# A change to a kernel

A Trainium2 kernel in raw Bass. Each change is traced through the code before it is run; then its result is given, and at the end why.

## The inputs

From the reference program:

~~~python
kernel_name = 'mk_flamingo_gated_d2_seqx_r8_f5a1db'
~~~

The reference program's inputs, by name, type and shape:

~~~text
x: float32 [2, 256, 512]
ctx_4096: float32 [2, 512, 512]
mask_SxS2_bk0: bool [256, 512]
g_xattn: float32 [2]
g_ffn: float32 [2]
L0_xattn_x1_scale: float32 [1]
L0_xattn_x1_zp: float32 [1]
L0_xattn_x2_scale: float32 [1]
L0_xattn_x2_zp: float32 [1]
L0_ffn_W_base: float32 [512, 512]
L0_ffn_b_base: float32 [512]
L0_ffn_enc0: float32 [32, 512]
L0_ffn_enc1: float32 [8, 512]
L0_ffn_coefs0: float32 [3, 512, 32]
L0_ffn_coefs1: float32 [3, 512, 8]
L0_ffn_mask0: bool [3, 512, 32]
L0_ffn_mask1: bool [3, 512, 8]
L1_xattn_w_q: float32 [512, 512]
L1_xattn_w_k: float32 [128, 512]
L1_xattn_w_v: float32 [128, 512]
L1_xattn_w_out: float32 [512, 512]
L1_ffn_w_gate: float32 [1376, 512]
L1_ffn_w_up: float32 [1376, 512]
L1_ffn_w_down: float32 [512, 1376]
~~~

## The kernel

This version passes the check below. Parts that the changes do not touch are left out, as marked.

~~~python
from contextlib import ExitStack
import numpy as np
import concourse.bass as bass
from concourse import mybir
P = 128
B, SQ, SK, D = 2, 256, 512, 512
NT = B * SQ // P
KT = D // P
NH, DH, NG = 32, 16, 8
HG = NH // NG
ST = SK // P
NTERM = 6
Q_TERMS = ((0, 1, 2), (3, 4), (5,))
NPICK = 2
KS = NTERM * DH
KM = KS + 3
FF = 1376
FT = -(-FF // P)
FCH = ((0, 512), (512, 512), (1024, FF - 1024))
NE, R0, R1 = 3, 32, 8
RR = R0 + R1
VW = 32
NCHUNK = NT * NG
NSC = NCHUNK // 4
ROUND = 12582912.0
HIDE = -(2.0 ** 127)
EPS = 1e-5
RSQRT_SEED = 520464379.0
ROOT_G = -0.5 / (2.0 / 3.0) ** 0.4
F32, BF16, I32, U8, U32 = (mybir.dt.float32, mybir.dt.bfloat16, mybir.dt.int32, mybir.dt.uint8, mybir.dt.uint32)
ALU = mybir.AluOpType
ACT = mybir.ActivationFunctionType
AX = mybir.AxisListType
LN_PARTS = 6
LAG_T = 11
LAG_PV = 25
PREPARATION = [
    ("scalars",), ("products",), ("warm", 0, 1, 60), ("xstats", 0), ("warm", 0, 4, 10), ("ln0", 0, 1), ("ln0", 0, 2), ("ln0", 0, 3),
    ("cquant", 0), ("ln0", 0, 4), ("ln0", 0, 5), ("ln0q", 0), ("adapters",), ("csum", 0), ("q1T", 0), ("r", 0),
    ("p", 0), ("ln1", 0, 0), ("ln1", 0, 1), ("ln1", 0, 2), ("ln1", 0, 3), ("xstats", 1), ("xstats", 2),
    ("xstats", 3), ("ln1", 0, 4), ("ln0", 1, 1), ("vt",), ("vones",), ("ln0", 1, 2), ("ln0", 1, 3),
    ("warm", 0, 0, 42), ("ln0", 1, 4), ("ln0", 1, 5), ("ln0q", 1), ("ln1", 0, 5), ("ln0r", 1), ("pick",),
    ("ln0", 2, 5), ("we",), ("k", 0, 0), ("k", 0, 1), ("k", 0, 2), ("mask",), ("ln0q", 2), ("bias", 0), ("q1T", 1),
    ("k", 0, 3), ("v", 1, 0), ("hT", 0, 1), ("k", 1, 0), ("y0", 0, 0), ("y0", 0, 1), ("ksplit", 0), ("r", 1),
    ("y0", 0, 2), ("y0", 0, 3), ("y0up", 0), ("fabs", 0, 0), ("k", 1, 1), ("ln2", 0, 0), ("k", 1, 2), ("ln2", 0, 1),
    ("v", 1, 1), ("fabs", 0, 1), ("ln2", 0, 2), ("k", 1, 3), ("ln2", 0, 3), ("fabs", 0, 2), ("fabs", 0, 3),
    ("ln2", 0, 4), ("p", 1), ("ln0r", 2), ("ln2", 0, 5), ("fsum", 0), ("fscale", 0),
    ("fround", 0, 0), ("fclamp", 0, 0), ("ln1", 1, 0), ("ln1", 1, 1), ("ln1", 1, 2), ("fround", 0, 1),
    ("fclamp", 0, 1), ("ln1", 1, 3), ("hT", 0, 2), ("warm", 0, 2, 10), ("ln1", 1, 4), ("fround", 0, 2),
    ("fternary", 0, 0), ("fternary", 0, 1), ("ln1", 1, 5), ("q", 0, 0), ("fclamp", 0, 2), ("q1T", 2), ("qsplit", 0),
    ("q", 0, 1), ("q", 0, 2), ("q", 0, 3), ("v", 0, 0), ("bias", 1), ("hT", 1, 1), ("v", 1, 2),
    ("v", 1, 3), ("fround", 0, 3), ("cquant", 1), ("y0", 1, 0), ("y0", 1, 1), ("y0", 1, 2), ("y0", 1, 3),
    ("y0up", 1), ("ln2", 1, 0), ("ln2", 1, 1), ("qpick", 0, 0), ("qpick", 0, 1), ("ln2", 1, 2), ("ln2", 1, 3),
    ("v", 0, 1), ("v", 0, 2), ("ln2", 1, 4), ("v", 0, 3), ("ln2", 1, 5), ("ksplit", 1), ("fclamp", 0, 3),
    ("hT", 1, 2), ("fternary", 0, 2), ("csum", 1), ("r", 2), ("p", 2),
]
FILL = {
    1: [("fternary", 0, 3)], 2: [("q", 1, 0)], 4: [("q", 1, 1)], 5: [("q", 1, 2), ("ln0", 3, 5)], 6: [("ln0q", 3)],
    9: [("vcopy", 0), ("vcopy", 1)], 10: [("q", 1, 3)], 11: [("ln0r", 3)], 12: [("ln1", 2, 0)],
    13: [("ln1", 2, 1), ("warm", 0, 3, 10)], 14: [("q1T", 3)], 16: [("r", 3)], 17: [("fload", 1)],
    19: [("ln1", 2, 2)], 24: [("ln1", 2, 3), ("ln1", 2, 4), ("qsplit", 1)], 25: [("ln1", 2, 5)],
    26: [("p", 3), ("fabs", 1, 0)], 27: [("bias", 2), ("fabs", 1, 1)], 28: [("hT", 2, 1), ("keepT",)],
    30: [("fabs", 1, 2), ("y0", 2, 0), ("y0", 2, 1), ("fabs", 1, 3), ("y0", 2, 2), ("y0", 2, 3)],
    32: [("y0up", 2), ("fsum", 1)], 38: [("fscale", 1), ("fround", 1, 0)],
# ... lines 65 to 68 left out
    49: [("ln1", 3, 1), ("aT", 0, 1), ("y1", 0, 0), ("ln1", 3, 2), ("y1", 0, 1)],
    50: [("fclamp", 1, 3), ("y1", 0, 2), ("fternary", 1, 3)], 51: [("ln1", 3, 3), ("y1", 0, 3), ("y1up", 0)],
    52: [("ln1", 3, 4)], 53: [("hT", 2, 2)], 54: [("q", 2, 0), ("q", 2, 1)], 55: [("q", 2, 2), ("fload", 2)],
    56: [("q", 2, 3), ("ln1", 3, 5), ("qsplit", 2)],
    58: [("fabs", 2, 0), ("ln3", 0, 0), ("bias", 3), ("ln3", 0, 1), ("ln3", 0, 2), ("hT", 3, 1)],
    59: [("ln3", 0, 3), ("ln3", 0, 4), ("ln3", 0, 5), ("ln3", 0, 6)],
    60: [("fabs", 2, 1), ("y0", 3, 0), ("fabs", 2, 2)], 61: [("y0", 3, 1)],
# ... lines 76 to 79 left out
    77: [("ffactors", 0), ("ln2", 3, 5)], 78: [("gu", 0, 1, 1), ("oT", 3)],
    80: [("hT", 3, 2), ("gu", 0, 2, 0), ("fclamp", 2, 0)], 81: [("fclamp", 2, 1), ("hidden", 0, 1)],
    82: [("q", 3, 0), ("q", 3, 1), ("fround", 2, 3), ("aT", 1, 0)], 83: [("aT", 1, 1)],
    84: [("y1", 1, 0), ("q", 3, 2), ("q", 3, 3), ("gu", 0, 2, 1), ("qsplit", 3), ("y1", 1, 1)],
    86: [("y1", 1, 2), ("y1", 1, 3), ("y1up", 1)], 89: [("hidden", 0, 2), ("ln3", 1, 0)],
    90: [("ln3", 1, 1), ("fternary", 2, 0)], 91: [("fclamp", 2, 2), ("fq", 0, 0), ("fq", 0, 1)], 94: [("oT", 4)],
    99: [("fclamp", 2, 3)], 104: [("fternary", 2, 1), ("fternary", 2, 2)], 105: [("fq", 0, 2), ("fq", 0, 3)],
# ... lines 87 to 109 left out
}
CLAMPED = (2,)
S_BANKS, T_BANKS = 3, 2
KEEP_FROM = 8
KEEP_ST = (0, 2)
def by_keep(c, s):
    return c >= KEEP_FROM and s in KEEP_ST
def blocks(t):
    return ((0, 4), (4, 8), (8, FT)) if t == NT - 1 else ((0, 8), (8, FT))
def schedule():
    s = list(PREPARATION)
    steps = 4 * NCHUNK
    for j in range(max(FILL) + 1):
        if 0 <= j < steps:
            s.append(("s", j))
        if 4 <= j < steps + 4:
            if j % 4 < 2:
                s.append(("maxsplit", j // 4 - 1, j % 4))
        if (j - LAG_T + 1) % 4 == 0 and 0 <= (j - LAG_T + 1) // 4 < NCHUNK:
            s.append(("m", (j - LAG_T + 1) // 4))
        if 0 <= j - LAG_T < steps:
            s.append(("t", (j - LAG_T) // 4, (j - LAG_T) % 4))
            if by_keep((j - LAG_T) // 4, (j - LAG_T) % 4):
# ... lines 133 to 142 left out
def drain_stage(use):
    kind = use[0]
    other = {"k": "ksplit", "q": "qsplit", "v": "vcopy", "y0": "y0up", "y1": "y1up", "y2": "y2up", "o": "oev"}
    if kind in other:
        return (other[kind],) + use[1:]
    return {"we": ("we",), "g": ("gu",) + use[1:] + (0,), "u": ("hidden",) + use[1:]}.get(kind, use)
def psum_uses(stages):
# ... lines 150 to 153 left out
    def take(use, now, banks):
        drained_at = at[drain_stage(use)]
        if now < at[("s", 0)] < drained_at:
            banks = late if drained_at < at[("t", 0, 0)] else late[T_BANKS:]
        i = min(banks, key=lambda b: busy_until[b])
        if busy_until[i] >= now and spare and banks is pool:
            i = min(spare, key=lambda b: busy_until[b])
        assert busy_until[i] < now or use[0] == "we", f"no bank is free for {use}"
        where[use] = (i, count[i])
        count[i] += 1
        busy_until[i] = at[drain_stage(use)]
    for now, stage in enumerate(stages):
        kind = stage[0]
# ... lines 167 to 170 left out
        elif kind == "t":
            spare = []
            take(stage, now, [S_BANKS + (ST * stage[1] + stage[2]) % T_BANKS])
        elif kind == "m":
            take(stage, now, pool)
        elif kind == "pv" and stage[2] == 0:
            take(("o", stage[1]), now, pool)
        elif kind == "tail":
# ... lines 179 to 184 left out
        elif kind in ("k", "v", "q", "y0", "y1", "y2"):
            if stage[2] == 0:
                take(stage[:2], now, pool)
        elif kind in ("warm", "vt", "csum", "q1T", "r", "p", "hT", "oT", "aT", "f1T", "f2T", "fscale", "qpick", "keepT"):
            take(stage, now, pool)
    return where
def gated_blocks_kernel(nc, x_in, ctx_in, ctxT_in, mask_in, scalars_in, wT_in, bias_in, enc_in, coef_in,
                        cmask_in, dft_in, wqT_in, wkvT_in, woT_in, wg_in, wu_in, wd_in, out):
    SCHEDULE = schedule()
    USE = psum_uses(SCHEDULE)
    ctx = ExitStack()
    with ctx:
        def sb(name, shape, dt):
            return ctx.enter_context(nc.sbuf_tensor(name, shape, dt))
        def sem(name):
            return ctx.enter_context(nc.semaphore(name))
        bank = [ctx.enter_context(nc.psum_tensor(f"bank{i}", [P, 512], F32)) for i in range(8)]
# ... lines 202 to 205 left out
        wT = sb("wT", [P, KT, D], F32)
        wqT = sb("wqT", [P, KT, D], F32)
        woT = sb("woT", [P, KT, D], F32)
        vp = sb("vp", [P, B * ST, NG, VW], F32)
        kst = sb("kst", [P, B, NG, SK], BF16)
        qst = sb("qst", [P, 2, NH, P], BF16)
        maskb = sb("maskb", [P, SQ // P, SK], BF16)
        ident_f = sb("ident_f", [P, P], F32)
        ident_b = sb("ident_b", [P, HG, P], BF16)
        ones_f = sb("ones_f", [P, P], F32)
        ones_b = sb("ones_b", [P, P], BF16)
        bias = sb("bias", [P, D], F32)
        tern = [sb(f"ternary{i}", [P, n], BF16) for i, n in enumerate((KT * FF, KT * FF, FT * D))]
        stage_w = sb("stage_w", [P, FT * D], F32)
        big = sb("big", [P, 4 * ST * 512], F32)
        ctx_n = big[:, 0:B * KT * D].rearrange("p (b k n) -> p b k n", b=B, k=KT)
        ctx_T = big[:, B * KT * D:2 * B * KT * D].rearrange("p (b k n) -> p b k n", b=B, k=KT)
        pt = big[:, :].rearrange("p (g s n) -> p g s n", g=4, s=ST)
        hid = sb("hid", [P, KT * D + 64], F32)
        dft = hid[:, 0:KT * D].rearrange("p (k n) -> p k n", k=KT)
# ... lines 226 to 229 left out
        wkvT = mixed[:, :].rearrange("p (w k n) -> p w k n", w=2, k=KT)
# ... lines 231 to 234 left out
        hT = sb("hT", [P, KT, P], F32)
# ... lines 236 to 239 left out
        q1, q1T = hq, hqT
# ... lines 241 to 249 left out
        minus = junk[0:KM - KS, 0:1, :]
        early = qst[:, 1, :, :].rearrange("p a b -> p (a b)").bitcast(F32)
        enc = early[:, 0:D]
        vt_sb = early[:, D:2 * D]
        coef = early[:, 2 * D:2 * D + KT * NE * RR].rearrange("p (k e r) -> p k e r", k=KT, e=NE)
        coef_rows = coef.rearrange("p k e r -> p k (e r)")
        cmask = early[:, 3 * D:3 * D + KT * NE * RR // 4].bitcast(U8).rearrange("p (k e r) -> p k e r", k=KT, e=NE)
        mask_u8 = early[:, 3 * D + P:3 * D + P + SQ // P * SK // 4].bitcast(U8).rearrange("p (a s) -> p a s", s=SK)
# ... lines 258 to 262 left out
        RS1, RS2, ZC1, ZC2, ALPHA, NAZ1, NAZ2, KZZ, WPROD, WDT, WOUT = range(11)
        rowt = sb("rowt", [P, 1], F32)
        unround = sb("unround", [P, 2], F32)
        mx = sb("mx", [P, 3, 3, HG], F32)
        mx_top = mx[:, :, :, :].rearrange("p c k h -> p (c k h)").bitcast(BF16).rearrange(
            "p (c k h two) -> p c k h two", c=3, k=3, two=2)[:, :, :, :, 1]
        rec = sb("rec", [P, HG, 4], F32)
        fs = sb("fs", [P, 2, 12], F32)
        wsum = sb("wsum", [P, 3, 4], F32)
# ... lines 272 to 274 left out
        q_dram = [nc.dram_tensor(f"q_parts{t}", (3, DH, NH * P), BF16, kind="Internal").ap() for t in range(NT)]
        k_dram = [nc.dram_tensor(f"k_parts{b}", (3, DH, NG * SK), BF16, kind="Internal").ap() for b in range(B)]
        ld_x = [sem(f"x_loaded{t}") for t in range(NT)]
        ld_scal, ld_dft, ld_coef, ld_wT, ld_wq, ld_wkv, ld_wo, ld_mask, ld_bias = (
            sem(n + "_loaded") for n in ("scalars", "dft", "coefs", "wT", "wq", "wkv", "wo", "mask", "bias"))
        ld_enc = sem("enc_loaded")
        enc_cleared = sem("enc_cleared")
        ld_ctx0 = [sem(f"ctx0_loaded{k}") for k in range(KT)]
        ld_ctx1 = sem("ctx1_loaded")
        ld_ctxT0 = [sem(f"ctxT0_loaded{k}") for k in range(KT)]
        ld_ctxT1 = sem("ctxT1_loaded")
        ld_ffn = [sem(f"ffn_loaded{w}") for w in range(3)]
        parts_stored = [sem(f"parts_stored{i}") for i in range(3)]
        k_stacked = [sem(f"k_stacked{b}") for b in range(B)]
        q_stacked = [sem(f"q_stacked{t}") for t in range(NT)]
        out_stored = sem("out_stored")
        consts_ready = sem("consts_ready")
        ones_ready = sem("ones_ready")
        vones_ready = sem("vones_ready")
        minus_ready = sem("minus_ready")
        kones_ready = sem("kones_ready")
# ... lines 296 to 318 left out
        part2_ready = sem("part2_ready")
        part3_ready = sem("part3_ready")
        max_halved = sem("max_halved")
        max_split = sem("max_split")
        pv_done = sem("pv_done")
        hq_ready = sem("hq_ready")
        gate_squared = sem("gate_squared")
        hid_q_ready = sem("hid_q_ready")
# ... lines 327 to 333 left out
        pool_step = sem("pool_step")
        def free_bank(pe, use):
            i, before = USE[use]
            if before:
                pe.wait_ge(drained[i], before)
            return bank[i]
        def bank_at(pe, use, k):
            return free_bank(pe, use) if k == 0 else bank[USE[use][0]]
        def fill(use):
            return filled[USE[use][0]]
        def drain(use):
            return drained[USE[use][0]]
        def wait_filled(eng, use):
            i, before = USE[use]
            eng.wait_ge(filled[i], before + 1)
            return bank[i]
        def wait_drained(eng, use):
            i, before = USE[use]
            eng.wait_ge(drained[i], before + 1)
        def tb(t):
            return t // (SQ // P), t % (SQ // P)
        WFF = ((wg_in, KT * FF), (wu_in, KT * FF), (wd_in, FT * D))
        def piece(w, i):
            n = WFF[w][1] // 4
            return slice(i * n, (i + 1) * n)
        HT_ORDER = [s for s in SCHEDULE if s[0] == "hT"]
        HT_READER = {s: (("y0", s[1]) if s[2] == 1 else ("q", s[1])) for s in HT_ORDER}
        LN_H = [s for s in SCHEDULE if s[0] in ("ln1", "ln2") and s[2] == LN_PARTS - 1]
        KEEPS = [s for s in SCHEDULE if s[0] == "keep"]
        SPLITS = [s for s in SCHEDULE if s[0] in ("ksplit", "qsplit")]
        block = ctx.enter_context(nc.Block())
        @block.sync
        def _(sp):
            sp.dma_start(x[:, 0, :], x_in[:, 0, :]).then_inc(ld_x[0], 16)
            for k in range(KT):
                sp.dma_start(ctx_n[:, 0, k], ctx_in[0, :, k]).then_inc(ld_ctx0[k], 16)
            sp.dma_start(wkvT, wkvT_in).then_inc(ld_wkv, 16)
            for k in range(KT):
                sp.dma_start(ctx_T[:, 0, k], ctxT_in[0, :, k]).then_inc(ld_ctxT0[k], 16)
            sp.dma_start(coef, coef_in).then_inc(ld_coef, 16)
            sp.dma_start(cmask, cmask_in).then_inc(ld_coef, 16)
            sp.dma_start(dft, dft_in).then_inc(ld_dft, 16)
            sp.wait_ge(enc_cleared, 1)
            for half in range(2):
                sp.dma_start(enc[64 * half:64 * half + RR, :], enc_in).then_inc(ld_enc, 16)
            sp.dma_start(wT[:, :, :], wT_in).then_inc(ld_wT, 16)
            sp.dma_start(bias[:, :], bias_in.partition_broadcast(P)).then_inc(ld_bias, 16)
            for t in range(1, NT):
                sp.dma_start(x[:, t, :], x_in[:, t, :]).then_inc(ld_x[t], 16)
            sp.dma_start(wqT[:, :, :], wqT_in).then_inc(ld_wq, 16)
            sp.dma_start(mask_u8, mask_in).then_inc(ld_mask, 16)
            sp.dma_start(ctx_T[:, 1], ctxT_in[1]).then_inc(ld_ctxT1, 16)
            sp.dma_start(ctx_n[:, 1], ctx_in[1]).then_inc(ld_ctx1, 16)
            sp.wait_ge(minus_ready, 1)
            for b in range(B):
                sp.dma_start(kst[KS:KM, b, :, :], minus.broadcast_to([KM - KS, NG, SK])).then_inc(kones_ready, 16)
            sp.dma_start(stage_w[:, 0:WFF[0][1]], WFF[0][0]).then_inc(ld_ffn[0], 16)
            sp.dma_start(woT[:, :, :], woT_in).then_inc(ld_wo, 16)
            for stage in SCHEDULE:
                kind = stage[0]
                if kind in ("ksplit", "qsplit"):
                    n, i = SPLITS.index(stage), stage[1]
                    dram, done = (k_dram[i], k_stacked[i]) if kind == "ksplit" else (q_dram[i], q_stacked[i])
                    for part in range(3):
                        if part == 0:
                            wait_drained(sp, (kind[0], i))
                        else:
                            sp.wait_ge((part2_ready, part3_ready)[part - 1], n + 1)
                        sp.dma_start(dram[part].rearrange("d (g n) -> g d n", g=NG),
                                     parts[:, part, :]).then_inc(parts_stored[part], 16)
                    if kind == "qsplit" and i >= 2:
                        wait_filled(sp, ("t", NG * (i - 2) + NG - 1, ST - 1))
                    if kind == "qsplit" and i == 1:
                        wait_filled(sp, ("we", KT - 1))
                        sp.wait_ge(mask_ready, SQ // P)
                    if kind == "ksplit":
                        for part in range(3):
                            sp.wait_ge(parts_stored[part], 16 * (n + 1))
                        for term, count in ((0, 3), (3, 2), (5, 1)):
                            sp.dma_start(kst[term * DH:(term + count) * DH, i, :, :],
                                         dram[0:count].rearrange("a d n -> (a d) n")).then_inc(done, 16)
                    else:
                        h0 = 0 if i else NPICK * HG
                        for part, terms in enumerate(Q_TERMS):
                            sp.wait_ge(parts_stored[part], 16 * (n + 1))
                            for term in terms:
                                sp.dma_start(qst[term * DH:(term + 1) * DH, i % 2, h0:NH, :],
                                             dram[part, :, h0 * P:NH * P]).then_inc(done, 16)
                elif kind == "y2up":
                    t = stage[1]
                    wait_drained(sp, ("y2", t))
                    sp.dma_start(out[t * P:(t + 1) * P, :], x[:, t, :]).then_inc(out_stored, 16)
            sp.wait_ge(out_stored, 16 * NT)
        @block.gpsimd
        def _(pool):
# ... lines 429 to 436 left out
            nc.gpsimd.affine_select(out=ident_f[:, :], in_=ident_f[:, :], compare_op=ALU.not_equal, fill=1.0, base=0,
                                    pattern=[[-1, P]], channel_multiplier=1).then_inc(pool_step, 1)
            pool.wait_ge(pool_step, 2)
            nc.gpsimd.tensor_copy(ident_b[:, 0, :], ident_f[:, :]).then_inc(consts_ready, 1)
            nc.gpsimd.tensor_copy(ident_b[:, 1, :], ident_f[:, :]).then_inc(consts_ready, 1)
            pool.wait_ge(consts_ready, 2)
            nc.gpsimd.tensor_copy(ident_b[:, 2:4, :].rearrange("p a b -> p (a b)").bitcast(U32),
                                  ident_b[:, 0:2, :].rearrange("p a b -> p (a b)").bitcast(U32)).then_inc(pool_step, 1)
            pool.wait_ge(pool_step, 3)
            for stage in SCHEDULE:
                kind = stage[0]
                if kind == "pick":
# ... lines 449 to 456 left out
                    for part in range(3):
                        for term in range(NTERM):
                            if term not in Q_TERMS[part]:
                                nc.gpsimd.memset(pick[:, :, part, term, :], 0.0).then_inc(pick_ready, 1)
                    pool.wait_ge(pick_ready, 2 * NTERM)
                elif kind == "vones":
                    nc.gpsimd.memset(vp[:, :, :, :], 0.0).then_inc(pool_step, 1)
                    pool.wait_ge(pool_step, 4)
                    nc.gpsimd.memset(vp[:, :, :, DH:DH + 1], 1.0).then_inc(vones_ready, 1)
                elif kind == "keep":
                    c, i = stage[1:]
# ... lines 468 to 519 left out
        def _(pe):
            mm, tr = nc.tensor.matmul, nc.tensor.transpose
            for stage in SCHEDULE:
                kind, t = stage[0], (stage[1] if len(stage) > 1 else 0)
                b, nt = tb(t)
                if kind == "warm":
                    pe.wait_ge(ones_ready, 2)
                    o = free_bank(pe, stage)
                    for n in range(stage[3]):
                        i = mm(o[:, 0:P], ones_b[:, :], ones_b[:, :], start=True, stop=True)
                        if n >= stage[3] - 2:
                            i.then_inc((fill(stage), drain(stage))[n - stage[3] + 2], 1)
                elif kind == "vt":
                    pe.wait_ge(adapters_ready, 1)
                    pe.wait_ge(ld_dft, 16)
                    o = free_bank(pe, stage)
                    for k in range(0, KT, 2):
                        for half in range(2):
                            i = mm(o[64 * half:64 * (half + 1), :], coef_rows[:, k + half, 0:64], dft[:, k + half, :], start=(k == 0),
                                   stop=(k == KT - 2))
                    i.then_inc(fill(stage), 1)
                elif kind == "we":
                    pe.wait_ge(ld_enc, 32)
# ... lines 543 to 614 left out
                elif kind == "k":
                    k = stage[2]
                    o = bank_at(pe, ("k", t), k)
                    if k == 0:
                        pe.wait_ge(ld_wkv, 16)
                    pe.wait_ge(ld_ctxT1 if t else ld_ctxT0[k], 16)
                    i = mm(o[:, :], wkvT[:, 0, k, :], ctx_T[:, t, k, :], start=(k == 0), stop=(k == KT - 1))
                    if k == KT - 1:
                        i.then_inc(fill(("k", t)), 1)
                elif kind == "v":
                    c = stage[2]
                    o = bank_at(pe, ("v", t), c)
                    if c == 0:
                        pe.wait_ge(ld_wkv, 16)
                    for k in range(KT):
                        if c == 0:
                            pe.wait_ge(ld_ctxT1 if t else ld_ctxT0[k], 16)
                        i = mm(o[:, c * P:(c + 1) * P], ctx_T[:, t, k, c * P:(c + 1) * P], wkvT[:, 1, k, :],
                               start=(k == 0), stop=(k == KT - 1))
                    if c == ST - 1:
# ... lines 635 to 639 left out
                elif kind == "s":
# ... lines 641 to 650 left out
                    o = free_bank(pe, stage)
                    mm(o[:, :], qst[0:KS, tile % 2, g * HG + hh, :], kst[0:KS, tb(tile)[0], g, :], start=True,
                       stop=True).then_inc(fill(stage), 1)
                elif kind == "m":
                    c = stage[1]
                    pe.wait_ge(max_split, c + 1)
                    o = free_bank(pe, stage)
                    for hh in range(HG):
                        i = mm(o[KS:KM, hh * P:(hh + 1) * P], mx_top[:, c % 3, :, hh], ident_b[:, 0, :], start=True, stop=True)
                    i.then_inc(fill(stage), 1)
                elif kind == "t":
                    c, s = stage[1:]
                    tile, g = c // NG, c % NG
                    b, nt = tb(tile)
                    if s == 0:
                        wait_drained(pe, ("m", c))
                        if c == 0:
                            pe.wait_ge(kones_ready, 16 * B)
                            pe.wait_ge(pool_step, 3)
                            pe.wait_ge(mask_ready, SQ // P)
                    o = free_bank(pe, stage)
                    i = mm(o[:, :], kst[0:KM, b, g, s * P:(s + 1) * P],
                           qst[0:KM, tile % 2, g * HG:(g + 1) * HG, :], start=True, stop=by_keep(c, s))
                    if not by_keep(c, s):
                        i = mm(o[:, :], maskb[:, nt, s * P:(s + 1) * P], ident_b[:, :, :], start=False, stop=True)
                    i.then_inc(fill(stage), 1)
                elif kind == "keepT":
                    pe.wait_ge(mask_ready, SQ // P)
# ... lines 679 to 760 left out
        def _(act):
# ... lines 762 to 765 left out
            for stage in SCHEDULE:
# ... lines 767 to 845 left out
                elif kind == "fternary" and stage[2] not in CLAMPED:
# ... lines 847 to 849 left out
                    act.wait_ge(unround_ready, 2)
                    fn(tern[w][:, piece(w, i)], stage_w[:, piece(w, i)], ACT.Tanh, scale=16.0,
                       bias=unround[:, 0:1]).then_inc(ternary_ready, 1)
                elif kind == "m":
                    c = stage[1]
                    o = wait_filled(act, stage)
                    fn(qst[KS:KM, c // NG % 2, c % NG * HG:(c % NG + 1) * HG, :],
                       o[KS:KM, :].rearrange("p (h n) -> p h n", h=HG), ACT.Copy).then_inc(drain(stage), 1)
                elif kind == "t":
                    c, s = stage[1:]
                    o = wait_filled(act, stage)
# ... lines 861 to 911 left out
        def _(dve):
            v = nc.vector
            steps, last = [0], {}
            def link(chain, i):
                steps[0] += 1
                last[chain] = steps[0]
                i.then_inc(dve_step, 1)
            def after(chain):
                dve.wait_ge(dve_step, last[chain])
# ... lines 921 to 955 left out
            def before(stage, kind):
                s = [a for a in SCHEDULE[:SCHEDULE.index(stage)] if a[0] == kind]
                return s[-1] if s else None
            link("hidden", v.memset(hid_qs[0][:, FF:FT * P], 0.0))
            after("hidden")
            for stage in SCHEDULE:
                kind, t = stage[0], (stage[1] if len(stage) > 1 else 0)
# ... lines 963 to 1009 left out
                        v.tensor_scalar(ctx_n[:, t, k, :], ctx_n[:, t, k, :], 255.0, ROUND, ALU.min,
                                        ALU.add).then_inc(ctx_rounded, 1)
                elif kind == "we":
                    dve.wait_ge(ld_wT, 16)
                    for k in range(KT):
                        o = wait_filled(dve, ("we", k))
                        v.tensor_tensor(wT[:, k, :], o[:, :], wT[:, k, :], ALU.add).then_inc(drain(("we", k)), 1)
                elif kind == "csum":
                    o = wait_filled(dve, stage)
# ... lines 1019 to 1074 left out
                elif kind == "s":
# ... lines 1076 to 1080 left out
                    elif j == 0:
                        dve.wait_ge(kones_ready, 16 * B)
                    if hh == 0 and c >= 3:
                        wait_filled(dve, ("m", c - 3))
                    v.tensor_tensor_reduce(junk[:, j % 2, :], o[:, :], maskb[:, tb(c // NG)[1], :], 1.0, HIDE, ALU.add, ALU.max,
                                           mx[:, c % 3, 0, hh:hh + 1]).then_inc(drain(stage), 1)
                elif kind == "oT":
                    sc = stage[1]
                    ov = wait_filled(dve, stage)[:, :].rearrange("p (h g s) -> p h g s", h=HG, g=4)
                    if sc >= 2:
                        wait_filled(dve, ("aT", sc // 2 - 1, sc % 2))
                    link("oT", v.reciprocal(rec[:, :, :], ov[:, :, :, DH]))
                    dst = attn[:, (sc % 2) * 256:(sc % 2 + 1) * 256].rearrange("p (g h d) -> p h g d", g=4, h=HG)
# ... lines 1094 to 1205 left out
def inverse_transform():
    j = np.arange(D)
    m = np.empty((D, D))
    m[0] = 1 / np.sqrt(D)
    for k in range(1, (D - 1) // 2 + 1):
        m[2 * k - 1] = np.sqrt(2 / D) * np.cos(2 * np.pi * k * j / D)
        m[2 * k] = np.sqrt(2 / D) * np.sin(2 * np.pi * k * j / D)
    m[D - 1] = (-1.0) ** j / np.sqrt(D)
    return (0.5 * m).astype(np.float32)
def rows_on_partitions(a):
    return a.reshape(-1, P, a.shape[-1]).transpose(1, 0, 2)
def kernel(**inputs):
# ... lines 1218 to 1223 left out
    coefs = np.concatenate([a["L0_ffn_coefs0"], a["L0_ffn_coefs1"]], axis=2)
# ... lines 1225 to 1247 left out
    t = {k: nc.dram_tensor(f"in_{k}", v.shape, mybir.dt.from_np(v.dtype), kind="ExternalInput").ap()
         for k, v in arrays.items()}
    out = nc.dram_tensor("out", (B * SQ, D), F32, kind="ExternalOutput").ap()
# ... lines 1251 to 1256 left out
~~~

## The check

Each version is built for the chip and then run in the instruction-level simulator with its race detector on. The run must end, and the outputs must be finite and agree with the reference within bounds. A version can fail by a data race, a semaphore race, a deadlock, NaN or inf, wrong values, a read of memory that it has not written, or a refusal by the build. The simulator fills memory that was never written with NaN and refuses most reads of bytes that still belong to an earlier tile.

## Change 1, to the kernel above

~~~diff
--- before.py
+++ after.py
@@ -32,33 +32,39 @@
 ACT = mybir.ActivationFunctionType
 AX = mybir.AxisListType
 LN_PARTS = 6
+LAG_M = 7
 LAG_T = 11
 LAG_PV = 25
 PREPARATION = [
+    ("load_x", 0), ("load_ctx", 0), ("load_ctx", 1), ("load_ctx", 2), ("load_ctx", 3), ("load_wkv",),
+    ("load_ctxT", 0), ("load_ctxT", 1), ("load_ctxT", 2), ("load_ctxT", 3), ("load_adapters",), ("load_dft", 0),
+    ("load_dft", 1), ("load_enc",), ("load_wT", 0), ("load_wT", 1), ("load_wT", 2), ("load_wT", 3), ("load_bias",),
+    ("load_x", 1), ("load_x", 2), ("load_x", 3), ("load_wq",), ("load_mask",), ("load_ctxT", 4), ("load_ctxT", 5),
+    ("load_ctxT", 6), ("load_ctxT", 7), ("load_ctx", 4), ("load_ones",), ("load_gate",), ("load_wo",),
     ("scalars",), ("products",), ("warm", 0, 1, 60), ("xstats", 0), ("warm", 0, 4, 10), ("ln0", 0, 1), ("ln0", 0, 2), ("ln0", 0, 3),
     ("cquant", 0), ("ln0", 0, 4), ("ln0", 0, 5), ("ln0q", 0), ("adapters",), ("csum", 0), ("q1T", 0), ("r", 0),
     ("p", 0), ("ln1", 0, 0), ("ln1", 0, 1), ("ln1", 0, 2), ("ln1", 0, 3), ("xstats", 1), ("xstats", 2),
     ("xstats", 3), ("ln1", 0, 4), ("ln0", 1, 1), ("vt",), ("vones",), ("ln0", 1, 2), ("ln0", 1, 3),
     ("warm", 0, 0, 42), ("ln0", 1, 4), ("ln0", 1, 5), ("ln0q", 1), ("ln1", 0, 5), ("ln0r", 1), ("pick",),
     ("ln0", 2, 5), ("we",), ("k", 0, 0), ("k", 0, 1), ("k", 0, 2), ("mask",), ("ln0q", 2), ("bias", 0), ("q1T", 1),
-    ("k", 0, 3), ("v", 1, 0), ("hT", 0, 1), ("k", 1, 0), ("y0", 0, 0), ("y0", 0, 1), ("ksplit", 0), ("r", 1),
+    ("k", 0, 3), ("v", 1, 0), ("hT", 0, 1), ("k", 1, 0), ("y0", 0, 0), ("y0", 0, 1), ("ksplit", 0), ("kstack", 0), ("r", 1),
     ("y0", 0, 2), ("y0", 0, 3), ("y0up", 0), ("fabs", 0, 0), ("k", 1, 1), ("ln2", 0, 0), ("k", 1, 2), ("ln2", 0, 1),
     ("v", 1, 1), ("fabs", 0, 1), ("ln2", 0, 2), ("k", 1, 3), ("ln2", 0, 3), ("fabs", 0, 2), ("fabs", 0, 3),
     ("ln2", 0, 4), ("p", 1), ("ln0r", 2), ("ln2", 0, 5), ("fsum", 0), ("fscale", 0),
     ("fround", 0, 0), ("fclamp", 0, 0), ("ln1", 1, 0), ("ln1", 1, 1), ("ln1", 1, 2), ("fround", 0, 1),
     ("fclamp", 0, 1), ("ln1", 1, 3), ("hT", 0, 2), ("warm", 0, 2, 10), ("ln1", 1, 4), ("fround", 0, 2),
-    ("fternary", 0, 0), ("fternary", 0, 1), ("ln1", 1, 5), ("q", 0, 0), ("fclamp", 0, 2), ("q1T", 2), ("qsplit", 0),
+    ("fternary", 0, 0), ("fternary", 0, 1), ("ln1", 1, 5), ("q", 0, 0), ("fclamp", 0, 2), ("q1T", 2), ("qsplit", 0), ("qstack", 0),
     ("q", 0, 1), ("q", 0, 2), ("q", 0, 3), ("v", 0, 0), ("bias", 1), ("hT", 1, 1), ("v", 1, 2),
     ("v", 1, 3), ("fround", 0, 3), ("cquant", 1), ("y0", 1, 0), ("y0", 1, 1), ("y0", 1, 2), ("y0", 1, 3),
     ("y0up", 1), ("ln2", 1, 0), ("ln2", 1, 1), ("qpick", 0, 0), ("qpick", 0, 1), ("ln2", 1, 2), ("ln2", 1, 3),
-    ("v", 0, 1), ("v", 0, 2), ("ln2", 1, 4), ("v", 0, 3), ("ln2", 1, 5), ("ksplit", 1), ("fclamp", 0, 3),
+    ("v", 0, 1), ("v", 0, 2), ("ln2", 1, 4), ("v", 0, 3), ("ln2", 1, 5), ("ksplit", 1), ("kstack", 1), ("fclamp", 0, 3),
     ("hT", 1, 2), ("fternary", 0, 2), ("csum", 1), ("r", 2), ("p", 2),
 ]
 FILL = {
     1: [("fternary", 0, 3)], 2: [("q", 1, 0)], 4: [("q", 1, 1)], 5: [("q", 1, 2), ("ln0", 3, 5)], 6: [("ln0q", 3)],
     9: [("vcopy", 0), ("vcopy", 1)], 10: [("q", 1, 3)], 11: [("ln0r", 3)], 12: [("ln1", 2, 0)],
     13: [("ln1", 2, 1), ("warm", 0, 3, 10)], 14: [("q1T", 3)], 16: [("r", 3)], 17: [("fload", 1)],
-    19: [("ln1", 2, 2)], 24: [("ln1", 2, 3), ("ln1", 2, 4), ("qsplit", 1)], 25: [("ln1", 2, 5)],
+    19: [("ln1", 2, 2)], 24: [("ln1", 2, 3), ("ln1", 2, 4), ("qsplit", 1), ("qstack", 1)], 25: [("ln1", 2, 5)],
     26: [("p", 3), ("fabs", 1, 0)], 27: [("bias", 2), ("fabs", 1, 1)], 28: [("hT", 2, 1), ("keepT",)],
     30: [("fabs", 1, 2), ("y0", 2, 0), ("y0", 2, 1), ("fabs", 1, 3), ("y0", 2, 2), ("y0", 2, 3)],
     32: [("y0up", 2), ("fsum", 1)], 38: [("fscale", 1), ("fround", 1, 0)],
@@ -69,7 +75,7 @@
     49: [("ln1", 3, 1), ("aT", 0, 1), ("y1", 0, 0), ("ln1", 3, 2), ("y1", 0, 1)],
     50: [("fclamp", 1, 3), ("y1", 0, 2), ("fternary", 1, 3)], 51: [("ln1", 3, 3), ("y1", 0, 3), ("y1up", 0)],
     52: [("ln1", 3, 4)], 53: [("hT", 2, 2)], 54: [("q", 2, 0), ("q", 2, 1)], 55: [("q", 2, 2), ("fload", 2)],
-    56: [("q", 2, 3), ("ln1", 3, 5), ("qsplit", 2)],
+    56: [("q", 2, 3), ("ln1", 3, 5), ("qsplit", 2), ("qstack", 2)],
     58: [("fabs", 2, 0), ("ln3", 0, 0), ("bias", 3), ("ln3", 0, 1), ("ln3", 0, 2), ("hT", 3, 1)],
     59: [("ln3", 0, 3), ("ln3", 0, 4), ("ln3", 0, 5), ("ln3", 0, 6)],
     60: [("fabs", 2, 1), ("y0", 3, 0), ("fabs", 2, 2)], 61: [("y0", 3, 1)],
@@ -80,7 +86,7 @@
     77: [("ffactors", 0), ("ln2", 3, 5)], 78: [("gu", 0, 1, 1), ("oT", 3)],
     80: [("hT", 3, 2), ("gu", 0, 2, 0), ("fclamp", 2, 0)], 81: [("fclamp", 2, 1), ("hidden", 0, 1)],
     82: [("q", 3, 0), ("q", 3, 1), ("fround", 2, 3), ("aT", 1, 0)], 83: [("aT", 1, 1)],
-    84: [("y1", 1, 0), ("q", 3, 2), ("q", 3, 3), ("gu", 0, 2, 1), ("qsplit", 3), ("y1", 1, 1)],
+    84: [("y1", 1, 0), ("q", 3, 2), ("q", 3, 3), ("gu", 0, 2, 1), ("qsplit", 3), ("qstack", 3), ("y1", 1, 1)],
     86: [("y1", 1, 2), ("y1", 1, 3), ("y1up", 1)], 89: [("hidden", 0, 2), ("ln3", 1, 0)],
     90: [("ln3", 1, 1), ("fternary", 2, 0)], 91: [("fclamp", 2, 2), ("fq", 0, 0), ("fq", 0, 1)], 94: [("oT", 4)],
     99: [("fclamp", 2, 3)], 104: [("fternary", 2, 1), ("fternary", 2, 2)], 105: [("fq", 0, 2), ("fq", 0, 3)],
@@ -110,6 +116,9 @@
 }
 CLAMPED = (2,)
 S_BANKS, T_BANKS = 3, 2
+MROWS = 3
+TQ = 32
+NQB = P // TQ
 KEEP_FROM = 8
 KEEP_ST = (0, 2)
 def by_keep(c, s):
@@ -125,8 +134,8 @@
         if 4 <= j < steps + 4:
             if j % 4 < 2:
                 s.append(("maxsplit", j // 4 - 1, j % 4))
-        if (j - LAG_T + 1) % 4 == 0 and 0 <= (j - LAG_T + 1) // 4 < NCHUNK:
-            s.append(("m", (j - LAG_T + 1) // 4))
+        if (j - LAG_M) % 4 == 0 and 0 <= (j - LAG_M) // 4 < NCHUNK:
+            s.append(("m", (j - LAG_M) // 4))
         if 0 <= j - LAG_T < steps:
             s.append(("t", (j - LAG_T) // 4, (j - LAG_T) % 4))
             if by_keep((j - LAG_T) // 4, (j - LAG_T) % 4):
@@ -171,8 +180,6 @@
         elif kind == "t":
             spare = []
             take(stage, now, [S_BANKS + (ST * stage[1] + stage[2]) % T_BANKS])
-        elif kind == "m":
-            take(stage, now, pool)
         elif kind == "pv" and stage[2] == 0:
             take(("o", stage[1]), now, pool)
         elif kind == "tail":
@@ -211,7 +218,7 @@
         qst = sb("qst", [P, 2, NH, P], BF16)
         maskb = sb("maskb", [P, SQ // P, SK], BF16)
         ident_f = sb("ident_f", [P, P], F32)
-        ident_b = sb("ident_b", [P, HG, P], BF16)
+        ident_b = sb("ident_b", [P, 1, P], BF16)
         ones_f = sb("ones_f", [P, P], F32)
         ones_b = sb("ones_b", [P, P], BF16)
         bias = sb("bias", [P, D], F32)
@@ -263,9 +270,11 @@
         RS1, RS2, ZC1, ZC2, ALPHA, NAZ1, NAZ2, KZZ, WPROD, WDT, WOUT = range(11)
         rowt = sb("rowt", [P, 1], F32)
         unround = sb("unround", [P, 2], F32)
-        mx = sb("mx", [P, 3, 3, HG], F32)
+        mx = sb("mx", [P, 3, 4, HG], F32)
+        mx_all = mx[:, :, :, :].rearrange("p c k h -> p (c k h)").bitcast(BF16).rearrange("p (c n) -> p c n", c=3)
         mx_top = mx[:, :, :, :].rearrange("p c k h -> p (c k h)").bitcast(BF16).rearrange(
-            "p (c k h two) -> p c k h two", c=3, k=3, two=2)[:, :, :, :, 1]
+            "p (c k h two) -> p c k h two", c=3, k=4, two=2)[:, :, :, :, 1]
+        mturn = sb("mturn", [P, MROWS, TQ], BF16)
         rec = sb("rec", [P, HG, 4], F32)
         fs = sb("fs", [P, 2, 12], F32)
         wsum = sb("wsum", [P, 3, 4], F32)
@@ -275,14 +284,15 @@
         q_dram = [nc.dram_tensor(f"q_parts{t}", (3, DH, NH * P), BF16, kind="Internal").ap() for t in range(NT)]
         k_dram = [nc.dram_tensor(f"k_parts{b}", (3, DH, NG * SK), BF16, kind="Internal").ap() for b in range(B)]
         ld_x = [sem(f"x_loaded{t}") for t in range(NT)]
-        ld_scal, ld_dft, ld_coef, ld_wT, ld_wq, ld_wkv, ld_wo, ld_mask, ld_bias = (
-            sem(n + "_loaded") for n in ("scalars", "dft", "coefs", "wT", "wq", "wkv", "wo", "mask", "bias"))
+        ld_scal, ld_coef, ld_wq, ld_wkv, ld_wo, ld_mask, ld_bias = (
+            sem(n + "_loaded") for n in ("scalars", "coefs", "wq", "wkv", "wo", "mask", "bias"))
         ld_enc = sem("enc_loaded")
+        ld_dft = [sem(f"dft_loaded{i}") for i in range(KT // 2)]
+        ld_wT = [sem(f"wT_loaded{k}") for k in range(KT)]
         enc_cleared = sem("enc_cleared")
         ld_ctx0 = [sem(f"ctx0_loaded{k}") for k in range(KT)]
         ld_ctx1 = sem("ctx1_loaded")
-        ld_ctxT0 = [sem(f"ctxT0_loaded{k}") for k in range(KT)]
-        ld_ctxT1 = sem("ctxT1_loaded")
+        ld_ctxT = [sem(f"ctxT_loaded{i}") for i in range(B * KT)]
         ld_ffn = [sem(f"ffn_loaded{w}") for w in range(3)]
         parts_stored = [sem(f"parts_stored{i}") for i in range(3)]
         k_stacked = [sem(f"k_stacked{b}") for b in range(B)]
@@ -319,7 +329,10 @@
         part2_ready = sem("part2_ready")
         part3_ready = sem("part3_ready")
         max_halved = sem("max_halved")
+        max_padded = sem("max_padded")
         max_split = sem("max_split")
+        max_turned = sem("max_turned")
+        max_placed = [sem(f"max_placed{i}") for i in range(MROWS)]
         pv_done = sem("pv_done")
         hq_ready = sem("hq_ready")
         gate_squared = sem("gate_squared")
@@ -364,36 +377,47 @@
         block = ctx.enter_context(nc.Block())
         @block.sync
         def _(sp):
-            sp.dma_start(x[:, 0, :], x_in[:, 0, :]).then_inc(ld_x[0], 16)
-            for k in range(KT):
-                sp.dma_start(ctx_n[:, 0, k], ctx_in[0, :, k]).then_inc(ld_ctx0[k], 16)
-            sp.dma_start(wkvT, wkvT_in).then_inc(ld_wkv, 16)
-            for k in range(KT):
-                sp.dma_start(ctx_T[:, 0, k], ctxT_in[0, :, k]).then_inc(ld_ctxT0[k], 16)
-            sp.dma_start(coef, coef_in).then_inc(ld_coef, 16)
-            sp.dma_start(cmask, cmask_in).then_inc(ld_coef, 16)
-            sp.dma_start(dft, dft_in).then_inc(ld_dft, 16)
-            sp.wait_ge(enc_cleared, 1)
-            for half in range(2):
-                sp.dma_start(enc[64 * half:64 * half + RR, :], enc_in).then_inc(ld_enc, 16)
-            sp.dma_start(wT[:, :, :], wT_in).then_inc(ld_wT, 16)
-            sp.dma_start(bias[:, :], bias_in.partition_broadcast(P)).then_inc(ld_bias, 16)
-            for t in range(1, NT):
-                sp.dma_start(x[:, t, :], x_in[:, t, :]).then_inc(ld_x[t], 16)
-            sp.dma_start(wqT[:, :, :], wqT_in).then_inc(ld_wq, 16)
-            sp.dma_start(mask_u8, mask_in).then_inc(ld_mask, 16)
-            sp.dma_start(ctx_T[:, 1], ctxT_in[1]).then_inc(ld_ctxT1, 16)
-            sp.dma_start(ctx_n[:, 1], ctx_in[1]).then_inc(ld_ctx1, 16)
-            sp.wait_ge(minus_ready, 1)
-            for b in range(B):
-                sp.dma_start(kst[KS:KM, b, :, :], minus.broadcast_to([KM - KS, NG, SK])).then_inc(kones_ready, 16)
-            sp.dma_start(stage_w[:, 0:WFF[0][1]], WFF[0][0]).then_inc(ld_ffn[0], 16)
-            sp.dma_start(woT[:, :, :], woT_in).then_inc(ld_wo, 16)
             for stage in SCHEDULE:
-                kind = stage[0]
-                if kind in ("ksplit", "qsplit"):
+                kind, i = stage[0], (stage[1] if len(stage) > 1 else 0)
+                if kind == "load_x":
+                    sp.dma_start(x[:, i, :], x_in[:, i, :]).then_inc(ld_x[i], 16)
+                elif kind == "load_ctx":
+                    if i < KT:
+                        sp.dma_start(ctx_n[:, 0, i], ctx_in[0, :, i]).then_inc(ld_ctx0[i], 16)
+                    else:
+                        sp.dma_start(ctx_n[:, 1], ctx_in[1]).then_inc(ld_ctx1, 16)
+                elif kind == "load_ctxT":
+                    sp.dma_start(ctx_T[:, i // KT, i % KT], ctxT_in[i // KT, :, i % KT]).then_inc(ld_ctxT[i], 16)
+                elif kind == "load_wkv":
+                    sp.dma_start(wkvT, wkvT_in).then_inc(ld_wkv, 16)
+                elif kind == "load_adapters":
+                    sp.dma_start(coef, coef_in).then_inc(ld_coef, 16)
+                    sp.dma_start(cmask, cmask_in).then_inc(ld_coef, 16)
+                elif kind == "load_dft":
+                    sp.dma_start(dft[:, 2 * i:2 * i + 2], dft_in[:, 2 * i:2 * i + 2]).then_inc(ld_dft[i], 16)
+                elif kind == "load_enc":
+                    sp.wait_ge(enc_cleared, 1)
+                    for half in range(2):
+                        sp.dma_start(enc[64 * half:64 * half + RR, :], enc_in).then_inc(ld_enc, 16)
+                elif kind == "load_wT":
+                    sp.dma_start(wT[:, i, :], wT_in[:, i]).then_inc(ld_wT[i], 16)
+                elif kind == "load_bias":
+                    sp.dma_start(bias[:, :], bias_in.partition_broadcast(P)).then_inc(ld_bias, 16)
+                elif kind == "load_wq":
+                    sp.dma_start(wqT[:, :, :], wqT_in).then_inc(ld_wq, 16)
+                elif kind == "load_mask":
+                    sp.dma_start(mask_u8, mask_in).then_inc(ld_mask, 16)
+                elif kind == "load_ones":
+                    sp.wait_ge(minus_ready, 1)
+                    for b in range(B):
+                        sp.dma_start(kst[KS:KM, b, :, :], minus.broadcast_to([KM - KS, NG, SK])).then_inc(kones_ready, 16)
+                elif kind == "load_gate":
+                    sp.dma_start(stage_w[:, 0:WFF[0][1]], WFF[0][0]).then_inc(ld_ffn[0], 16)
+                elif kind == "load_wo":
+                    sp.dma_start(woT[:, :, :], woT_in).then_inc(ld_wo, 16)
+                elif kind in ("ksplit", "qsplit"):
                     n, i = SPLITS.index(stage), stage[1]
-                    dram, done = (k_dram[i], k_stacked[i]) if kind == "ksplit" else (q_dram[i], q_stacked[i])
+                    dram = k_dram[i] if kind == "ksplit" else q_dram[i]
                     for part in range(3):
                         if part == 0:
                             wait_drained(sp, (kind[0], i))
@@ -401,12 +425,16 @@
                             sp.wait_ge((part2_ready, part3_ready)[part - 1], n + 1)
                         sp.dma_start(dram[part].rearrange("d (g n) -> g d n", g=NG),
                                      parts[:, part, :]).then_inc(parts_stored[part], 16)
-                    if kind == "qsplit" and i >= 2:
+                elif kind in ("kstack", "qstack"):
+                    i = stage[1]
+                    n = SPLITS.index((kind[0] + "split", i))
+                    dram, done = (k_dram[i], k_stacked[i]) if kind == "kstack" else (q_dram[i], q_stacked[i])
+                    if kind == "qstack" and i >= 2:
                         wait_filled(sp, ("t", NG * (i - 2) + NG - 1, ST - 1))
-                    if kind == "qsplit" and i == 1:
+                    if kind == "qstack" and i == 1:
                         wait_filled(sp, ("we", KT - 1))
                         sp.wait_ge(mask_ready, SQ // P)
-                    if kind == "ksplit":
+                    if kind == "kstack":
                         for part in range(3):
                             sp.wait_ge(parts_stored[part], 16 * (n + 1))
                         for term, count in ((0, 3), (3, 2), (5, 1)):
@@ -419,6 +447,12 @@
                             for term in terms:
                                 sp.dma_start(qst[term * DH:(term + 1) * DH, i % 2, h0:NH, :],
                                              dram[part, :, h0 * P:NH * P]).then_inc(done, 16)
+                elif kind == "m":
+                    c = stage[1]
+                    sp.wait_ge(max_turned, c + 1)
+                    for qb in range(NQB):
+                        sp.dma_start(qst[KS:KM, c // NG % 2, c % NG * HG:(c % NG + 1) * HG, qb * TQ:(qb + 1) * TQ],
+                                     mturn[qb * TQ + 1:qb * TQ + 1 + 2 * 3 * HG:2, c % MROWS, :]).then_inc(max_placed[c % MROWS], 16)
                 elif kind == "y2up":
                     t = stage[1]
                     wait_drained(sp, ("y2", t))
@@ -438,11 +472,6 @@
                                     pattern=[[-1, P]], channel_multiplier=1).then_inc(pool_step, 1)
             pool.wait_ge(pool_step, 2)
             nc.gpsimd.tensor_copy(ident_b[:, 0, :], ident_f[:, :]).then_inc(consts_ready, 1)
-            nc.gpsimd.tensor_copy(ident_b[:, 1, :], ident_f[:, :]).then_inc(consts_ready, 1)
-            pool.wait_ge(consts_ready, 2)
-            nc.gpsimd.tensor_copy(ident_b[:, 2:4, :].rearrange("p a b -> p (a b)").bitcast(U32),
-                                  ident_b[:, 0:2, :].rearrange("p a b -> p (a b)").bitcast(U32)).then_inc(pool_step, 1)
-            pool.wait_ge(pool_step, 3)
             for stage in SCHEDULE:
                 kind = stage[0]
                 if kind == "pick":
@@ -461,7 +490,7 @@
                     pool.wait_ge(pick_ready, 2 * NTERM)
                 elif kind == "vones":
                     nc.gpsimd.memset(vp[:, :, :, :], 0.0).then_inc(pool_step, 1)
-                    pool.wait_ge(pool_step, 4)
+                    pool.wait_ge(pool_step, 3)
                     nc.gpsimd.memset(vp[:, :, :, DH:DH + 1], 1.0).then_inc(vones_ready, 1)
                 elif kind == "keep":
                     c, i = stage[1:]
@@ -531,9 +560,9 @@
                             i.then_inc((fill(stage), drain(stage))[n - stage[3] + 2], 1)
                 elif kind == "vt":
                     pe.wait_ge(adapters_ready, 1)
-                    pe.wait_ge(ld_dft, 16)
                     o = free_bank(pe, stage)
                     for k in range(0, KT, 2):
+                        pe.wait_ge(ld_dft[k // 2], 16)
                         for half in range(2):
                             i = mm(o[64 * half:64 * (half + 1), :], coef_rows[:, k + half, 0:64], dft[:, k + half, :], start=(k == 0),
                                    stop=(k == KT - 2))
@@ -617,7 +646,7 @@
                     o = bank_at(pe, ("k", t), k)
                     if k == 0:
                         pe.wait_ge(ld_wkv, 16)
-                    pe.wait_ge(ld_ctxT1 if t else ld_ctxT0[k], 16)
+                    pe.wait_ge(ld_ctxT[KT * t + k], 16)
                     i = mm(o[:, :], wkvT[:, 0, k, :], ctx_T[:, t, k, :], start=(k == 0), stop=(k == KT - 1))
                     if k == KT - 1:
                         i.then_inc(fill(("k", t)), 1)
@@ -628,7 +657,7 @@
                         pe.wait_ge(ld_wkv, 16)
                     for k in range(KT):
                         if c == 0:
-                            pe.wait_ge(ld_ctxT1 if t else ld_ctxT0[k], 16)
+                            pe.wait_ge(ld_ctxT[KT * t + k], 16)
                         i = mm(o[:, c * P:(c + 1) * P], ctx_T[:, t, k, c * P:(c + 1) * P], wkvT[:, 1, k, :],
                                start=(k == 0), stop=(k == KT - 1))
                     if c == ST - 1:
@@ -651,28 +680,20 @@
                     o = free_bank(pe, stage)
                     mm(o[:, :], qst[0:KS, tile % 2, g * HG + hh, :], kst[0:KS, tb(tile)[0], g, :], start=True,
                        stop=True).then_inc(fill(stage), 1)
-                elif kind == "m":
-                    c = stage[1]
-                    pe.wait_ge(max_split, c + 1)
-                    o = free_bank(pe, stage)
-                    for hh in range(HG):
-                        i = mm(o[KS:KM, hh * P:(hh + 1) * P], mx_top[:, c % 3, :, hh], ident_b[:, 0, :], start=True, stop=True)
-                    i.then_inc(fill(stage), 1)
                 elif kind == "t":
                     c, s = stage[1:]
                     tile, g = c // NG, c % NG
                     b, nt = tb(tile)
                     if s == 0:
-                        wait_drained(pe, ("m", c))
+                        pe.wait_ge(max_placed[c % MROWS], 16 * NQB * (c // MROWS + 1))
                         if c == 0:
                             pe.wait_ge(kones_ready, 16 * B)
-                            pe.wait_ge(pool_step, 3)
                             pe.wait_ge(mask_ready, SQ // P)
                     o = free_bank(pe, stage)
                     i = mm(o[:, :], kst[0:KM, b, g, s * P:(s + 1) * P],
                            qst[0:KM, tile % 2, g * HG:(g + 1) * HG, :], start=True, stop=by_keep(c, s))
                     if not by_keep(c, s):
-                        i = mm(o[:, :], maskb[:, nt, s * P:(s + 1) * P], ident_b[:, :, :], start=False, stop=True)
+                        i = mm(o[:, :], maskb[:, nt, s * P:(s + 1) * P], ident_b[:, 0:1, :].broadcast_to([P, HG, P]), start=False, stop=True)
                     i.then_inc(fill(stage), 1)
                 elif kind == "keepT":
                     pe.wait_ge(mask_ready, SQ // P)
@@ -850,11 +871,6 @@
                     act.wait_ge(unround_ready, 2)
                     fn(tern[w][:, piece(w, i)], stage_w[:, piece(w, i)], ACT.Tanh, scale=16.0,
                        bias=unround[:, 0:1]).then_inc(ternary_ready, 1)
-                elif kind == "m":
-                    c = stage[1]
-                    o = wait_filled(act, stage)
-                    fn(qst[KS:KM, c // NG % 2, c % NG * HG:(c % NG + 1) * HG, :],
-                       o[KS:KM, :].rearrange("p (h n) -> p h n", h=HG), ACT.Copy).then_inc(drain(stage), 1)
                 elif kind == "t":
                     c, s = stage[1:]
                     o = wait_filled(act, stage)
@@ -956,6 +972,8 @@
             def before(stage, kind):
                 s = [a for a in SCHEDULE[:SCHEDULE.index(stage)] if a[0] == kind]
                 return s[-1] if s else None
+            v.memset(mx[:, :, 3, :], 0.0).then_inc(max_padded, 1)
+            dve.wait_ge(max_padded, 1)
             link("hidden", v.memset(hid_qs[0][:, FF:FT * P], 0.0))
             after("hidden")
             for stage in SCHEDULE:
@@ -1010,8 +1028,8 @@
                         v.tensor_scalar(ctx_n[:, t, k, :], ctx_n[:, t, k, :], 255.0, ROUND, ALU.min,
                                         ALU.add).then_inc(ctx_rounded, 1)
                 elif kind == "we":
-                    dve.wait_ge(ld_wT, 16)
-                    for k in range(KT):
+                    for k in range(KT):
+                        dve.wait_ge(ld_wT[k], 16)
                         o = wait_filled(dve, ("we", k))
                         v.tensor_tensor(wT[:, k, :], o[:, :], wT[:, k, :], ALU.add).then_inc(drain(("we", k)), 1)
                 elif kind == "csum":
@@ -1081,12 +1099,20 @@
                     elif j == 0:
                         dve.wait_ge(kones_ready, 16 * B)
                     if hh == 0 and c >= 3:
-                        wait_filled(dve, ("m", c - 3))
+                        dve.wait_ge(max_turned, c - 2)
                     v.tensor_tensor_reduce(junk[:, j % 2, :], o[:, :], maskb[:, tb(c // NG)[1], :], 1.0, HIDE, ALU.add, ALU.max,
                                            mx[:, c % 3, 0, hh:hh + 1]).then_inc(drain(stage), 1)
+                elif kind == "m":
+                    c = stage[1]
+                    dve.wait_ge(max_split, c + 1)
+                    if c >= MROWS:
+                        dve.wait_ge(max_placed[c % MROWS], 16 * NQB * (c // MROWS))
+                    v.transpose(mturn[:, c % MROWS, :], mx_all[:, c % 3, :]).then_inc(max_turned, 1)
                 elif kind == "oT":
                     sc = stage[1]
                     ov = wait_filled(dve, stage)[:, :].rearrange("p (h g s) -> p h g s", h=HG, g=4)
+                    if sc:
+                        wait_drained(dve, ("oT", sc - 1))
                     if sc >= 2:
                         wait_filled(dve, ("aT", sc // 2 - 1, sc % 2))
                     link("oT", v.reciprocal(rec[:, :, :], ov[:, :, :, DH]))
~~~

### Trace

1. The diff, hunk by hunk.
- Constants: LAG_M=7, MROWS=3, TQ=32, NQB=4.
- Schedule: `load_*` stages at the front; `kstack`/`qstack` placed directly after each `ksplit`/`qsplit`; `m` moves from j=4c+10 to j=4c+7.
- `psum_uses`: `m` takes no bank.
- SBUF: `ident_b` shrinks from 4 copies to 1; `mx` grows to [P,3,4,HG]; `mx_all` view and `mturn` [P,3,32] BF16 are new.
- Semaphores: `ld_dft` becomes 2, `ld_wT` 4, `ld_ctxT` 8; `max_padded`, `max_turned` and `max_placed`[3] are new.
- SP: loads become stages; stacking is split from storing; `m` issues four DMAs into `qst[KS:KM]`.
- Pool: three copies become one; the vones wait goes from 4 to 3.
- PE: `m` is gone; `t` waits on `max_placed` and reads a broadcast identity; `vt`, `k`, `v` wait on split loads.
- ACT: `m` is gone.
- DVE: pad memset, `m` transpose, per-k `we` waits, the mx reuse wait, and a wait in `oT`.

2. Load order. The new list reads x0, ctx 0-3, wkv, ctxT 0-3, adapters, dft 0-1, enc, wT 0-3, bias, x 1-3, wq, mask, ctxT 4-7, ctx 4, ones, gate, wo. That is the old SP order, with dft, wT and the second ctxT cut up. `sp.wait_ge(enc_cleared, 1)` and `sp.wait_ge(minus_ready, 1)` keep their places, so SP blocks where it did. All `load_*` stages precede the first split. This closes.

3. Split loads. `load_dft` i covers k rows 2i and 2i+1. In `vt`, k=0 waits `ld_dft[0]` and reads rows 0, 1; k=2 waits `ld_dft[1]` and reads rows 2, 3. `we` waits `ld_wT[k]` before adding into row k. `k` waits `ld_ctxT[KT*t+k]`: t=1, k=3 gives index 7, loaded by `ctx_T[:, 7//4, 7%4]`. `v` waits for all four at c==0, and c=1..3 follow on PE. Each semaphore receives one 16. Closed by `pe.wait_ge(ld_ctxT[KT * t + k], 16)`.

4. Splits and stacks on SP. `n = SPLITS.index((kind[0] + "split", i))` gives "ksplit" or "qsplit", the same n as before. The parts waits `16 * (n + 1)` remain before the DRAM reads, and nothing sits between split and stack. Order and counts are unchanged.

5. Layout of the transpose. Per c, `mx` has 4*4 fp32, which is 32 bf16 elements. Element 2*(4k+h)+1 is the top half of part k, head h. The Trainium skill, VectorE page, says a DVE transpose works on independent 32x32 blocks and SBUF is a legal output. A [128,32] operand is four such blocks, one per quadrant: `mturn[32qb+e, n] = mx_all[32qb+n, e]`. The DMA source starts at 32qb+1, step 2, stop 32qb+25: odd e 1..23, 12 rows in (k,h) order. For qb=3 the rows are 97..119, inside 128. The destination is 3 partitions x 4 heads x 32 columns at qb*32, also in (k,h,n) order, 384 elements each side. Over qb 0..3 all 128 columns are written. The old path used the same `mx_top` values through an identity matmul and a bf16 copy, so the values match.

6. Does the DMA mis-address by stepping partitions in a later dim? Source as written is [12,32] with the partition in dim 0; destination is [3,4,32], also partition in dim 0. Neither side has a later partition step. Unequal dims already occur in `dram[part].rearrange("d (g n) -> g d n", g=NG)` against `parts[:, part, :]` (8x16 rows against 128). By the DMA page's rule k divides both 3 and 12, so k=3, one destination partition and four source rows each. The remaining increments are written by the sequencer and the total is 16. Closed.

7. Are all 32 columns of `mx_all` written before the transpose? Part 0 comes from the score reductions. Parts 1 and 2 come from `maxsplit`, whose body is left out; its completion was taken by the old PE through `max_split, c + 1`, and DVE now uses the same count. Part 3 is written by `v.memset(mx[:, :, 3, :], 0.0).then_inc(max_padded, 1)`, awaited by DVE at once. The transposed low halves are arbitrary bits that may look like bf16 NaN. Only odd rows leave `mturn`, so none reaches an output. Whether an intermediate finite check objects is not shown.

8. `mx` reuse. Score stage c=3 sits at j=12 and waits `max_turned >= 1`; m(0) ran at j=7. At c=31 it waits 29, supplied by m(28) at j=119, before j=124. `maxsplit` c writes parts 1 and 2 only after the scores of c, hence after that wait. Closed.

9. `mturn` and `max_placed`. Each chunk adds 4*16=64. m(0), m(1), m(2) use slots 0, 1, 2 without a wait. m(3) waits slot 0 >= 64; m(16) waits slot 1 >= 64*5=320, from c=1,4,7,10,13; m(31) waits slot 1 >= 640. PE at t(0,0) waits 64, t(16,0) 384, t(31,0) 704. Could DMAs of c+3 fill the count of c early? Those issue only after `max_turned >= c+4`, and DVE m(c+3) first waits the full 64*(c//3+1). The DMA page's warning about sharing a semaphore in flight is met: only chunk c is in flight in its slot.

10. Write after read in `qst[KS:KM]`. Chunk c overwrites what t(c-16) read. t(16-16,3) is at j=14; s(16) is at j=64 on PE. The tensor page says matmuls complete in program order. DVE waits the s fills, then the split, then `max_turned`, which SP waits. For c=8..15 the half aliases `early`: enc, vt_sb, coef, mask bytes. m(8) at j=39 follows `qstack` 1 at j=24 on SP, with `wait_filled(sp, ("we", KT - 1))` and the `mask_ready` wait, so those reads are finished. No conflict.

11. Cycles. SP m(c) waits DVE m(c) at the same stage. Before it SP has `qstack` 2 at j=56 waiting t(7,3) at j=42, and `qstack` 3 at j=84 waiting t(15,3) at j=74. t(c,0) at 4c+11 needs m(c) at 4c+7; `maxsplit` ends at 4c+5. Every visible wait points back in the schedule, or to another engine in the same stage. No cycle shows.

12. Identity. `ident_b[:, 0:1, :].broadcast_to([P, HG, P])` is a step-0 free dim on the moving operand, 4*128=512 columns, partition step one row. The single copy is written by `nc.gpsimd.tensor_copy(ident_b[:, 0, :], ident_f[:, :])`. The removed pool_step wait guarded copies 2 and 3, now absent. The old `m` read copy 0 after only a `max_split` wait, so PE's ordering came from an earlier wait or through that chain. The `max_split` chain still runs through DVE and SP to `max_placed`. Pool steps: affine 2, vones memset 3, and its wait says 3. Waiters on `consts_ready`, now raised once by these lines, are partly in left-out code; no printed line needs 2.

13. Space and banks. `mx` +48 B, `mturn` +192 B, `ident_b` -768 B: smaller. Semaphores grow by 12. PSUM banks lose one user and counts are recomputed by `take`.

14. Orders lost with `m`. DVE used to learn from PE's m fill. The `rec` overwrite in `oT` now has `wait_drained(dve, ("oT", sc - 1))`, an earlier stage. Score fills still give DVE later PE progress, and `t` fills give it to ACT. Other same-engine reuses lie in left-out lines.

15. Weighing. No printed line yields a fault. The riskiest new access is the DMA from `mturn` into `qst[KS:KM]`, closed by `sp.wait_ge(max_turned, c + 1)` before it and the full-count `max_placed` waits after it. Remaining risk is a hidden order that the removed waits supplied, or an objection to the bf16 view of low halves. The forecast is a pass.

Verdict before the run: it passes the check (chance of passing: 70 in 100).

### Result

The version produced NaN or inf.

~~~text
NonfiniteError: mx has 2 nan elements, 0.048828125%
~~~

## Trying a fix

Step 7 named this hazard. The 2 NaN elements are 0.048828125% of 4096, which is 128 partitions times the 32 bf16 elements of `mx_all[:, c % 3, :]`. A repair must move these bits as integers, since low halves are not bf16 numbers.

~~~diff
--- before.py
+++ after.py
@@ -272,5 +272,5 @@
         unround = sb("unround", [P, 2], F32)
         mx = sb("mx", [P, 3, 4, HG], F32)
-        mx_all = mx[:, :, :, :].rearrange("p c k h -> p (c k h)").bitcast(BF16).rearrange("p (c n) -> p c n", c=3)
+        mx_all = mx[:, :, :, :].rearrange("p c k h -> p (c k h)").bitcast(mybir.dt.uint16).rearrange("p (c n) -> p c n", c=3)
         mx_top = mx[:, :, :, :].rearrange("p c k h -> p (c k h)").bitcast(BF16).rearrange(
             "p (c k h two) -> p c k h two", c=3, k=4, two=2)[:, :, :, :, 1]
@@ -1108,5 +1108,5 @@
                     if c >= MROWS:
                         dve.wait_ge(max_placed[c % MROWS], 16 * NQB * (c // MROWS))
-                    v.transpose(mturn[:, c % MROWS, :], mx_all[:, c % 3, :]).then_inc(max_turned, 1)
+                    v.transpose(mturn[:, c % MROWS, :].bitcast(mybir.dt.uint16), mx_all[:, c % 3, :]).then_inc(max_turned, 1)
                 elif kind == "oT":
                     sc = stage[1]
~~~

Both operands of the transpose become 2-byte integers of one dtype, so the low halves are moved without being read as numbers, and every odd row of `mturn` still holds the same bf16 bits for the DMA. Addresses, counts and space stay as they are. New risks are a refusal of the integer dtype by the transpose and a later ordering fault in left-out lines that the early stop hid. A pass remains more likely than not. Chance of passing: 77 in 100.

The patched version passed the check.

The run confirms that the NaN report came from the bf16 view of this transpose. It does not prove either hunk alone, and the patched version was not run on a chip. The same bits move between the same addresses, so the patch only quiets the check and gives up nothing. "A repair must move these bits as integers" is too strong: copying `mx_top` into a compact bf16 tile and transposing that would also keep the low halves out.

## Why change 1 failed

The deciding rule follows from the two runs: a NaN among the elements that a VectorE instruction reads as floating point fails the run, even if they are discarded later. Before the change the PE path read only `mx_top`, the top halves. By the code the DMAs take only odd rows of `mturn`, so a chip would likely be unharmed (not run).

The trace in hindsight. Step 7 saw the hazard and then set it aside, because none of these values reaches an output and because "Whether an intermediate finite check objects is not shown". The stated check lists "NaN or inf" as a failure besides asking for finite outputs, so clean outputs did not close the point. Step 15 left the same view as mere remaining risk; its sentences that no printed line yields a fault and that the DMA from `mturn` is the riskiest new access are false, since the printed transpose makes the read that failed.

The printed code was enough to find the read, though not to settle that the check inspects operands. Step 5 noted that the top values match the old path but did not compare which halves each instruction reads.

A count would have shown the size of the risk. Part 0 alone has 512 low halves per chunk, and 254 of the 65536 bit patterns are bf16 NaN. If the bits were near uniform, that gives about 2 per chunk, and over 32 chunks a NaN was close to certain. The layout in step 5 and the counts in steps 8 and 9 hold.

To carry over. When a change makes an engine read fp32 data through a bf16 view that includes the low halves, count how many of them can be NaN patterns under a check that inspects operands, even if the results are discarded. Moving such bits under an integer dtype avoids that reading.
